# A change to a kernel

A Trainium2 kernel in raw Bass. Each change is traced through the code before it is run; then its result is given, and at the end why.

## The inputs

The reference program's inputs, by name, type and shape:

~~~text
x: float32 [8, 512, 256]
cond_256: float32 [8, 64]
L0_cond_q_right: float32 [4, 64]
L0_cond_spectral_gate: float32 [1, 1, 1, 64]
L0_ffn_W_in: float32 [256, 256]
L0_ffn_b_in: float32 [256]
L0_ffn_W_gate: float32 [256, 8]
L0_ffn_b_gate: float32 [8]
L0_ffn_W1: float32 [8, 256, 1024]
L0_ffn_b1: float32 [8, 1024]
L0_ffn_W2: float32 [8, 1024, 256]
L0_ffn_b2: float32 [8, 256]
L0_ffn_W_out: float32 [256, 256]
L0_ffn_b_out: float32 [256]
~~~

## The kernel

This version passes the check below. Parts that the changes do not touch are left out, as marked.

~~~python
import concourse.bass as bass
from concourse import mybir
from contextlib import ExitStack
def moe_program(nc, x, cond, q_right, gate, W_in, b_in, W_gate, b_gate, W1, b1, W2, b2, W_out, b_out, out):
    f32, f16, bf16, i32 = mybir.dt.float32, mybir.dt.float16, mybir.dt.bfloat16, mybir.dt.int32
    ALU, ACT, AX = mybir.AluOpType, mybir.ActivationFunctionType, mybir.AxisListType
    P = 128
    N, D = x.shape
    E, _, F = W1.shape
    KD, KF = D // P, F // P
    NT = N // P
    K = 2
    TS = 256
    H = TS // P
    NTILE = (K * N + E * (TS - 1)) // TS
    NA = NTILE * H
    CH = D // 4
    NCOND = cond.shape[0]
    XG = 4
    NG = NT // XG
    NP = NT // 2
    LG = 2
    LQ4 = 4
    LT = NT // LG
    zbuf = nc.dram_tensor("z_by_token", (N, 2 * D), f16, kind="Internal").ap()
    ybuf = nc.dram_tensor("y_by_choice", (K * N + NTILE * TS, D), f32, kind="Internal").ap()
    ctx = ExitStack()
    with ctx:
        def sb(name, shape, dt):
            return ctx.enter_context(nc.sbuf_tensor(name, shape, dt))
        def sem(name):
            return ctx.enter_context(nc.semaphore(name))
        bank = [ctx.enter_context(nc.psum_tensor(f"bank{i}", [P, 512], f32)) for i in range(8)]
        FB = [bank[i] for i in (0, 1, 6, 7)]
        XB = [bank[i] for i in (2, 3)]
        YB = [bank[i] for i in (4, 5)]
        LB = [bank[i] for i in (6, 7)]
        TB = [bank[i] for i in (2, 3)]
        ZB = [bank[i] for i in (0, 1, 4, 5)]
        w1s = sb("w1s", [P, E, 2, KD, F], f16)
        w2s = sb("w2s", [P, E, 2, KF, D], f16)
        ident = sb("ident", [P, P], f32)
        ident16 = sb("ident16", [P, P], f16)
        ones = sb("ones", [P, P], f32)
        ones16 = sb("ones16", [P, P], f16)
        ones3 = sb("ones3", [3, P], bf16)
        before = sb("before", [P, P], f16)
        mask = sb("mask", [P, CH], f32)
        iota_row = sb("iota_row", [P, P], f32)
        iota_e = sb("iota_e", [P, E], f32)
        t16 = sb("t16", [P, NT], f16)
        iota16 = sb("iota16", [P, P, 2], f16)
        widx = sb("widx", [P, K, 2], f32)
        dhalf = sb("dhalf", [P, 2 * K, NA], f32)
        dsum = sb("dsum", [P, NA], f32)
        pad_row = sb("pad_row", [P, NA], f32)
        scan_keep = sb("scan_keep", [P, E, NT], f32)
        qsrc = sb("qsrc", [P, 4 + NCOND + 1], f32)
        wgr = sb("wgr", [P, KD, E], f32)
        brow = sb("brow", [E * KF + KD, P], f32)
        bgr = sb("bgr", [1, E], f32)
        b2b = sb("b2b", [P, E, D], f32)
        boutb = sb("boutb", [P, D], f32)
        wout = sb("wout", [P, KD, D], f32)
        lq = sb("lq", [P, 4, 4], f32)
        rq = sb("rq", [P, 4, 4], f32)
        coef = sb("coef", [P, 4, 4], f32)
        ctmp = sb("ctmp", [P, 4, 4], f32)
        nrm = sb("nrm", [P, 8, 2], f32)
        qsq = sb("qsq", [P, 16], f32)
        wg = sb("wg", [P, KD, P // LQ4], f32)
        bT = sb("bT", [P, E * KF + KD], f32)
        bg = sb("bg", [P, E], f32)
        front1 = w1s[:, 1:E].bitcast(f32).rearrange("p e l k f -> p (e l k f)")
        front2 = w2s[:, 1:E].bitcast(f32).rearrange("p e l k f -> p (e l k f)")
        def cut1(at, n, pattern, **sizes):
            return front1[:, at:at + n].rearrange(pattern, **sizes)
        def cut2(at, n, pattern, **sizes):
            return front2[:, at:at + n].rearrange(pattern, **sizes)
# ... lines 80 to 91 left out
        TE = NT * E
# ... lines 93 to 98 left out
        mx = sb("mx", [P, 6, NT], f32)
        route = sb("route", [P, K, NT], f32)
        cnt = sb("cnt", [P, 8, E], f32)
        cnti = sb("cnti", [P, 2, E], i32)
# ... lines 103 to 112 left out
        src = sb("src", [P, 2, NA], i32)
        tile_e = sb("tile_e", [1, NTILE], i32)
        te = front2[0:1, 8192:8192 + 2 * NTILE * E].rearrange("p (s a e) -> p s a e", s=2, a=NTILE)
        zss = sb("zss", [P, NT // 2], f32)
        xmax = sb("xmax", [P, NG + 2], f32)
# ... lines 118 to 137 left out
        kk = sb("kk", [P, 6, E], f32)
        cbits = sb("cbits", [P, 3, 2, E], i32)
        b1p = sb("b1p", [P, E, KF], f32)
        b1sq = sb("b1sq", [P, E, KF], f32)
        zj = sb("zj", [P, 2 * D], bf16)
        RAW = KD * F
        region = sb("region", [P, (3 * KF + 2 * KD) * TS + 4 * H * D + 2 * RAW], f32)
        midf = region[:, 0:KF * TS].rearrange("p (b c) -> p b c", b=4)
        xs = region[:, KF * TS:(KF + 2 * KD) * TS].bitcast(f16).rearrange("p (s l k t) -> p s l k t", s=2, l=2, k=KD)
        xsr = region[:, KF * TS:(KF + 2 * KD) * TS].bitcast(f16).rearrange("p (s m t) -> p s m t", s=2, m=2 * KD)
        mids = region[:, (KF + 2 * KD) * TS:(3 * KF + 2 * KD) * TS].bitcast(f16).rearrange(
            "p (s l b c) -> p s l b c", s=2, l=2, b=4)
        RG = (3 * KF + 2 * KD) * TS
        gx = region[:, RG:RG + 2 * H * D].bitcast(f16).rearrange("p (s h d) -> p s h d", s=2, h=H)
        ysb = region[:, RG + 2 * H * D:RG + 4 * H * D].rearrange("p (s h d) -> p s h d", s=2, h=H)
        RR = RG + 4 * H * D
        raw1 = region[:, RR:RR + RAW].rearrange("p (k f) -> p k f", k=KD)
# ... lines 155 to 157 left out
        CT = 2
        NS = NT // CT
        SF = CT * K * D
        fin1 = w1s[:, 1:E].bitcast(f32).rearrange("p e l k f -> p (e l k f)")
        fin2 = w2s[:, 1:E].bitcast(f32).rearrange("p e l k f -> p (e l k f)")
        NF1 = (E - 1) * KD * F // SF
        def pairs(i):
            at = fin1[:, i * SF:(i + 1) * SF] if i < NF1 else fin2[:, (i - NF1) * SF:(i - NF1 + 1) * SF]
            return at.rearrange("p (t k d) -> p t k d", t=CT, k=K)
        ztok, y1r = (fin2[:, (NS - NF1 + i) * SF:(NS - NF1 + i + 1) * SF].rearrange(
            "p (s t d) -> p s t d", s=2, t=CT) for i in range(2))
        zt = fin2[:, (NS - NF1 + 2) * SF:(NS - NF1 + 3) * SF].rearrange("p (s t k c) -> p s t k c", s=2, t=CT, k=KD)
        XC = NT // 4
# ... lines 171 to 173 left out
        def residual(i):
            c, q = divmod(i, XC // CT)
            return xres[c][:, q * CT * D:(q + 1) * CT * D].rearrange("p (t d) -> p t d", t=CT)
# ... lines 177 to 230 left out
        s_mh, s_mq = sem("mid_high"), sem("mid_split")
        s_yp, s_ys = sem("y_product"), sem("y_ready")
        s_sc = [sem(f"rows_scattered{i}") for i in range(2)]
        s_yi = [sem(f"pairs_loaded{i}") for i in range(NS)]
        s_y1 = sem("first_choice_scaled")
        s_z = sem("choices_mixed")
# ... lines 237 to 248 left out
        def quarter(j, i):
            if i < 2:
                return raw1[:, i, :], w1s[:, j, 0, i, :], w1s[:, j, 1, i, :], s12[:, j, 0:1].bitcast(f32)
            k = slice((i - 2) * KF // 2, (i - 1) * KF // 2)
            return tuple(a.rearrange("p k d -> p (k d)") for a in (raw2[:, k], w2s[:, j, 0, k], w2s[:, j, 1, k])
                         ) + (s12[:, j, 1:2].bitcast(f32),)
        def later(i, n):
            return not isinstance(i, int) or i >= n
        GT = NT * P * K // TS // E
        def tiles(eng, step):
            for a in range(GT):
                step(a, a % 2, 0, a)
            with eng.Fori(1, E - 1) as g:
                for t in range(GT):
                    step(g * GT + t, t % 2, g, t)
            for a in range((E - 1) * GT, NTILE):
                step(a, a % 2, a // GT, a % GT)
        def combine(step):
            for i in range(NS):
                step(i, i % 2)
        XB0 = 30
        @block.sync
        def _(sp):
# ... lines 272 to 280 left out
            sp.dma_start(wgr[:], W_gate.rearrange("(k p) n -> p k n", p=P)).then_inc(s_small, 16)
            sp.dma_start(brow[0:E * KF, :], b1.rearrange("e (c p) -> (e c) p", p=P)).then_inc(s_small, 16)
            sp.dma_start(brow[E * KF:E * KF + KD, :], b_in.rearrange("(k p) -> k p", p=P)).then_inc(s_small, 16)
            sp.dma_start(bgr[:], b_gate.rearrange("(a e) -> a e", a=1)).then_inc(s_small, 16)
            for g in range(1, NG):
# ... lines 286 to 288 left out
            def load_w1(j):
                e = sp.value_load(order_i[0:1, j:j + 1], min_val=0, max_val=E - 1)
                if j:
                    sp.wait_ge(s_wl, 4 * j - 2)
                sp.dma_start(raw1[:], W1[bass.ds(e, 1)].rearrange("e (k p) f -> p (e k) f", p=P)).then_inc(s_w1, 16)
            def load_w2(j):
                e = sp.value_load(order_i[0:1, j:j + 1], min_val=0, max_val=E - 1)
                if j:
                    sp.wait_ge(s_wl, 4 * j)
                sp.dma_start(raw2[:], W2[bass.ds(e, 1)].rearrange("e (k p) f -> p (e k) f", p=P)).then_inc(s_w2, 16)
                sp.dma_start(b2b[:, j, :], b2[bass.ds(e, 1), :].rearrange("e d -> (e d)").partition_broadcast(P)
                             ).then_inc(s_w2, 16)
            def turn(a):
                sp.wait_ge(s_g[a % 2], 16 * H * ((a + 1) // 2))
                if a >= 2:
                    sp.wait_ge(s_mp, 4 * (a - 1))
                for h in range(H):
                    sp.dma_start(xsr[:, a % 2, :, h * P:(h + 1) * P], gx[:, a % 2, h, :], transpose=True
                                 ).then_inc(s_xd[a % 2], 16)
            def load_residual():
                sp.wait_ge(s_wl, 4 * E)
                sp.wait_ge(s_yp, N // TS + 1)
                for c in range(4):
                    sp.dma_start(xres[c].rearrange("p (t d) -> p t d", t=XC), x_t[:, c * XC:(c + 1) * XC, :]
                                 ).then_inc(s_xf[c], 16)
            def store_z(i):
                sp.wait_ge(s_zlo, i + 1)
                sp.dma_start(z_t[:, 2 * i:2 * i + 2, :], zst[:, i % 4].rearrange("p t l d -> p t (l d)")
                             ).then_inc(s_zst[i % 4], 16)
# ... lines 318 to 327 left out
            load_w2(1)
            for a in range(NTILE):
                if a + 2 < NTILE:
                    turn(a + 2)
                j = a // GT + 2
                if a % GT == 1 and j < E:
                    load_w1(j)
                if a % GT == 2 and j < E:
                    load_w2(j)
                if a == XB0 - 3:
                    load_residual()
            sp.wait_ge(s_sc[0], 16 * H * ((NTILE + 1) // 2))
            sp.wait_ge(s_sc[1], 16 * H * (NTILE // 2))
            for i in range(NS):
                sp.dma_start(pairs(i), y_t[:, i * CT:(i + 1) * CT]).then_inc(s_yi[i], 16)
            sp.wait_ge(s_st, 16 * NS)
        @block.gpsimd
        def _(pool):
            chain = [0]
            def link(ins):
                chain[0] += 1
                ins.then_inc(s_pc, 1)
                pool.wait_ge(s_pc, chain[0])
            g = nc.gpsimd
            link(g.memset(ident[:], 0.0))
# ... lines 353 to 366 left out
            g.memset(wg[:], 0.0)
            g.iota(iota_row[:], [[1, P]], base=0, channel_multiplier=0, allow_small_or_imprecise_dtypes=True)
            g.iota(iota_e[:], [[1, E]], base=-E, channel_multiplier=0, allow_small_or_imprecise_dtypes=True)
            g.iota(t16[:], [[0, 2], [P, NT // 2]], base=1, channel_multiplier=1, allow_small_or_imprecise_dtypes=True)
            g.iota(iota16[:], [[1, P], [0, 2]], base=0, channel_multiplier=0, allow_small_or_imprecise_dtypes=True)
            g.iota(widx[:], [[1, K], [K * N // 2, 2]], base=0, channel_multiplier=0,
                   allow_small_or_imprecise_dtypes=True)
            g.iota(pad_row[:], [[P, NA]], base=K * N + 2, channel_multiplier=1,
                   allow_small_or_imprecise_dtypes=True)
            link(g.memset(scan_keep[:], 1.0))
            g.memset(scan_keep[:, :, 0:1], 0.0).then_inc(s_const, 1)
            def table(j):
                e = pool.value_load(order_i[0:1, j:j + 1], min_val=0, max_val=E - 1)
                pool.wait_ge(s_s, j + 1)
                hx = hf[:, 0:1]
                u, low, k2, k3, k4, k5 = (kk[:, i, j:j + 1] for i in range(6))
                link(g.tensor_copy(h12[:, j, :], hw[:, j, :]))
                link(g.tensor_scalar(u, h12[:, j, 0:1], hx, None, ALU.add))
                link(g.tensor_scalar(low, u, hbr[:, 1, j:j + 1], 0.0, ALU.subtract, ALU.max))
                link(g.tensor_scalar(k2, low, hbr[:, 2, j:j + 1], -1.0, ALU.subtract, ALU.mult))
                link(g.tensor_scalar(k3, h12[:, j, 0:1], k2, hzf[:, 1:2], ALU.add, ALU.add))
                link(g.tensor_scalar(k4, h12[:, j, 1:2], k2, 127.0 - 77.0, ALU.subtract, ALU.add))
                link(g.tensor_scalar(k5, k2, 127.0, None, ALU.add))
                link(g.tensor_scalar(cbits[:, :, 0, j:j + 1], kk[:, 3:6, j:j + 1], 1.0, 254.0, ALU.max, ALU.min))
                link(g.tensor_scalar(cbits[:, :, 1, j:j + 1], cbits[:, :, 0, j:j + 1], float(1 << 23), None,
                                     ALU.mult))
                g.tensor_tensor(b1p[:, j, :], bT[:, 0:E * KF].rearrange("p (e c) -> p e c", e=E)[
                    :, bass.ds(e, 1), :].rearrange("p e c -> p (e c)"),
                    cbits[:, 2, 1, j:j + 1].bitcast(f32).to_broadcast([P, KF]), ALU.mult).then_inc(s_tab, 1)
            def gather(a):
                for h in range(H):
                    at = src[:, 1, a * H + h:a * H + h + 1]
                    g.indirect_dma_start(out=gx[:, a % 2, h, :], out_offset=None, in_=zbuf,
                                         in_offset=bass.IndirectOffsetOnAxis(ap=at, axis=0)
                                         ).then_inc(s_g[a % 2] if a else s_f[h], 16)
            def scatter(a):
                pool.wait_ge(s_ys, a + 1)
                for h in range(H):
                    at = dst[:, a * H + h:a * H + h + 1]
                    g.indirect_dma_start(out=ybuf, out_offset=bass.IndirectOffsetOnAxis(ap=at, axis=0),
                                         in_=ysb[:, a % 2, h, :], in_offset=None).then_inc(s_sc[a % 2], 16)
            pool.wait_ge(s_idx, 1)
            for q in range(4):
                pool.wait_ge(s_zst[q], 16 * (NT // 8))
            gather(0)
            gather(1)
            pool.wait_ge(s_ho, 1)
            table(0)
            for a in range(NTILE):
                if a + 2 < NTILE:
                    if a == 0:
                        pool.wait_ge(s_r0p, 1)
                    else:
                        pool.wait_ge(s_xd[a % 2], 16 * H * ((a + 1) // 2))
                    gather(a + 2)
                if a % GT == 2 and a // GT + 1 < E:
                    table(a // GT + 1)
                if a:
                    scatter(a - 1)
            scatter(NTILE - 1)
            for i in range(NS):
                pool.wait_ge(s_o, i + 1)
                pool.dma_start(out_t[:, i * CT:(i + 1) * CT, :], residual(i)).then_inc(s_st, 16)
        @block.scalar
        def _(act):
            s = nc.scalar
            act.wait_ge(s_n2, 1)
            s.activation(nrm[:, 1, :], nrm[:, 0, :], ACT.Sqrt).then_inc(s_root, 1)
            def copy_xt(i):
                act.wait_ge(s_xtp, i + 1)
                s.activation(xt_sb[:, i].rearrange("p t k c -> p (t k c)"), TB[i % 2][:], ACT.Copy
                             ).then_inc(s_xt, 1)
            def exp(g):
                act.wait_ge(s_ml, g + 1)
                t = slice(g * LT, (g + 1) * LT)
                s.activation(ex[:, t], dl[:, t], ACT.Exp).then_inc(s_exp, 1)
            def z_out(i):
                act.wait_ge(s_zpr, i + 1)
                if i >= 4:
                    act.wait_ge(s_zst[i % 4], 16 * (i // 4))
                s.activation(zst[:, i % 4, :, 0, :], ZB[i % 4][:].rearrange("p (t d) -> p t d", t=2), ACT.Copy,
                             scale=sx[:, 0:1].bitcast(f32)).then_inc(s_zc, 1)
            def z_squares(i):
                act.wait_ge(s_zc, i + 1)
                if i:
                    act.wait_ge(s_zsq, i)
                s.activation(zj[:].rearrange("p (t d) -> p t d", t=2), zst[:, i % 4, :, 0, :], ACT.Square,
                             accum_out=zss[:, i:i + 1]).then_inc(s_zsq, 1)
            def w1_squares(j):
                act.wait_ge(s_w1, 16 * (j + 1))
                s.activation(w1s[:, j, 0].rearrange("p k f -> p (k f)"), raw1.rearrange("p k f -> p (k f)"),
                             ACT.Square, accum_out=wss[:, 0:1]).then_inc(s_sq1, 1)
            def w2_squares(j):
                act.wait_ge(s_w2, 32 * (j + 1))
                s.activation(w2s[:, j, 0].rearrange("p k f -> p (k f)"), raw2.rearrange("p k f -> p (k f)"),
                             ACT.Square, accum_out=wss[:, 1:2]).then_inc(s_sq2, 1)
            def piece(j, i):
                act.wait_ge(s_s, j + 1)
                raw, high, _, scale = quarter(j, i)
                s.activation(high, raw, ACT.Copy, scale=scale).then_inc(s_wh, 1)
            def copy_logits(g):
                act.wait_ge(s_lgp, g + 1)
                s.activation(lgt[:, g], LB[g][:], ACT.Copy).then_inc(s_lgc, 1)
            for i in range(NP // 2):
                copy_xt(i)
            copy_logits(0)
            for i in range(NP // 2, NP):
                copy_xt(i)
                if i == 9:
                    act.wait_ge(s_we, 1)
                    s.activation(zj[:], weff.rearrange("p k d -> p (k d)"), ACT.Square,
                                 accum_out=bss[:, E + 1:E + 2]).then_inc(s_wsq, 1)
            exp(0)
            copy_logits(1)
            act.wait_ge(s_sx, 1)
            act.wait_ge(s_wsq, 1)
            z_out(0)
            exp(1)
# ... lines 485 to 492 left out
            for i in range(4):
                piece(0, i)
            act.wait_ge(s_te, 1)
            act.wait_ge(s_ho, 1)
            act.wait_ge(s_r0p, 1)
            s.activation(xsr[:, 0, 0:KD].rearrange("p m t -> p (m t)"), XB[0][:].bitcast(f16)[:, 0:KD * TS], ACT.Copy
                         ).then_inc(s_r0h, 1)
            def tile(a, par, j):
                r = act.value_load(tile_e[0:1, a:a + 1], min_val=0, max_val=E - 1)
                if a % GT == 0 and j < E:
                    act.wait_ge(s_tab, j + 1)
                for b in range(4):
                    act.wait_ge(s_mp, a * 4 + (b + 1))
                    if a:
                        act.wait_ge(s_mq, a * 4 + (b - 3))
                    for c in range(2):
                        f = 2 * b + c
                        m = s.activation(midf[:, b, c * TS:(c + 1) * TS], FB[b][:, c * TS:(c + 1) * TS], ACT.Relu,
                                         bias=b1p[:, bass.ds(r, 1), f:f + 1].rearrange("p e c -> p (e c)"),
                                         scale=cbits[:, 0, 1, bass.ds(r, 1)].bitcast(f32))
                    m.then_inc(s_mf, 1)
                if j + 1 < E:
                    if a % GT == 0:
                        w1_squares(j + 1)
                        w2_squares(j + 1)
                    if 0 < a % GT < 3:
                        for i in range(2):
                            piece(j + 1, 2 * (a % GT - 1) + i)
            for a in range(NTILE):
                tile(a, a % 2, a // GT)
            def copy_mix(i, par):
                act.wait_ge(s_zp, i + 1)
                if i >= 2:
                    act.wait_ge(s_op, i - 1)
                s.activation(zt[:, par].rearrange("p t k c -> p (t k c)"), bank[par][:], ACT.Copy).then_inc(s_zt, 1)
            def scale_first(i, par):
                act.wait_ge(s_yi[i], 16)
                if i >= 2:
                    act.wait_ge(s_z, i - 1)
                for t in range(CT):
                    m = s.activation(y1r[:, par, t, :], pairs(i)[:, t, 0, :], ACT.Copy,
                                     scale=route[:, 0, i * CT + t:i * CT + t + 1])
                m.then_inc(s_y1, 1)
                if i >= 1:
                    copy_mix(i - 1, 1 - par)
            combine(scale_first)
            copy_mix(NS - 1, (NS - 1) % 2)
        @block.vector
        def _(dve):
            v = nc.vector
            chain = [0]
            def link(ins):
                chain[0] += 1
                ins.then_inc(s_dc, 1)
                dve.wait_ge(s_dc, chain[0])
            def bc(ap, shape):
                return ap.to_broadcast(shape)
            dve.wait_ge(s_q, 16 * 6)
            link(v.tensor_tensor(qsq[:, 0:4 + NCOND], qsrc[:, 0:4 + NCOND], qsrc[:, 0:4 + NCOND], ALU.mult))
            v.tensor_reduce(nrm[:, 2, 0:1], qsq[:, 0:4], AX.X, ALU.add)
            link(v.tensor_reduce(nrm[:, 2, 1:2], qsq[:, 4:4 + NCOND], AX.X, ALU.add))
            v.tensor_scalar(nrm[:, 0, :], nrm[:, 2, :], 1e-8, None, ALU.add).then_inc(s_n2, 1)
            LQ = [[0, -1, -2, -3], [1, 0, -3, 2], [2, 3, 0, -1], [3, -2, 1, 0]]
            RQ = [[0, 1, 2, 3], [-1, 0, -3, 2], [-2, 3, 0, -1], [-3, -2, 1, 0]]
            for table, first, signs in ((lq, 4, LQ), (rq, 0, RQ)):
                for i in range(4):
                    for j in range(4):
                        q = signs[i][j]
                        last = v.tensor_scalar(table[:, i, j:j + 1], qsrc[:, first + abs(q):first + abs(q) + 1],
                                               -1.0 if q < 0 else 1.0, None, ALU.mult)
            last.then_inc(s_lr, 1)
            dve.wait_ge(s_lr, 1)
            for m in range(4):
# ... lines 566 to 587 left out
            dve.wait_ge(s_btp, 1)
            v.tensor_copy(bT[:], bank[7][:, 0:E * KF + KD]).then_inc(s_bt, 1)
            dve.wait_ge(s_bt, 1)
            v.tensor_copy(binrep[:], bc(bT[:, E * KF:E * KF + KD].unsqueeze(2), [P, KD, P])).then_inc(s_rep, 1)
            dve.wait_ge(s_win, 16 * 2)
            for q in range(3):
# ... lines 594 to 601 left out
            def powers(j, at):
                dve.wait_ge(s_sp, j + 1)
                link(v.tensor_copy(wn[:, j], at))
                link(v.tensor_scalar(hw[:, j], wn[:, j].bitcast(i32), 24, None, ALU.logical_shift_right))
                link(v.tensor_scalar(hk[:, j], hw[:, j], -1.0, 204.0, ALU.mult, ALU.add))
                v.tensor_scalar(s12[:, j], hk[:, j], 23, None, ALU.logical_shift_left).then_inc(s_s, 1)
                dve.wait_ge(s_s, j + 1)
            def piece(j, i):
                raw, high, low, scale = quarter(j, i)
                dve.wait_ge(s_wh, 4 * j + i + 1)
                v.scalar_tensor_tensor(low, raw, scale, high, ALU.mult, ALU.subtract).then_inc(s_wl, 1)
            link(v.tensor_tensor(b1sq[:].rearrange("p e c -> p (e c)"), bT[:, 0:E * KF], bT[:, 0:E * KF], ALU.mult))
            link(v.tensor_tensor(binsq[:], bT[:, E * KF:E * KF + KD], bT[:, E * KF:E * KF + KD], ALU.mult))
            v.tensor_reduce(bss[:, E:E + 1], binsq[:], AX.X, ALU.add)
            v.tensor_reduce(bss[:, 0:E], b1sq[:], AX.X, ALU.add).then_inc(s_bsq, 1)
            def x_max(g):
                dve.wait_ge(s_x[g], 16)
                v.tensor_reduce(xmax[:, g:g + 1], xin[:, g * XG:(g + 1) * XG].rearrange("p t d -> p (t d)"), AX.X,
                                ALU.max, apply_absolute_value=True).then_inc(s_xmx, 1)
            for g in range(2):
                x_max(g)
# ... lines 623 to 633 left out
            def x_top():
                dve.wait_ge(s_xm1, 1)
                v.tensor_reduce(xtop[:], bank[5][0:1, 0:P], AX.X, ALU.max).then_inc(s_xm2, 1)
            def z_scale():
                dve.wait_ge(s_xm3, 1)
                v.tensor_copy(sqo[:, 1:1 + E], bank[5][:, 256:256 + E])
                link(v.tensor_scalar(zbd[:, 0:1], bank[5][:, 192:193], 2.0 * D, None, ALU.mult))
                link(v.tensor_tensor(zbd[:, 1:2], zbd[:, 0:1], bank[5][:, 257 + E:258 + E], ALU.mult))
                link(v.scalar_tensor_tensor(zbd[:, 2:3], bank[5][:, 256 + E:257 + E], 2.0, zbd[:, 1:2], ALU.mult,
                                            ALU.add))
                link(v.tensor_scalar(hz[:], zbd[:, 2:3].bitcast(i32), 24, None, ALU.logical_shift_right))
                link(v.tensor_scalar(sx[:, 1:2], hz[:], -1.0, 204.0, ALU.mult, ALU.add))
                v.tensor_scalar(sx[:, 0:1], sx[:, 1:2], 23, None, ALU.logical_shift_left).then_inc(s_sx, 1)
                dve.wait_ge(s_sx, 1)
            def exponents():
                v.tensor_scalar(ho[:, 1:1 + E], sqo[:, 1:1 + E].bitcast(i32), 24, None, ALU.logical_shift_right)
                link(v.tensor_copy(hzf[:, 0:1], hz[:]))
                v.tensor_copy(hf[:, 1:1 + E], ho[:, 1:1 + E])
                v.tensor_scalar(hzf[:, 1:2], hzf[:, 0:1], 127.0 - 154.0, None, ALU.add)
                link(v.tensor_scalar(hzf[:, 2:3], hzf[:, 0:1], -77.0, None, ALU.add))
            def z_low(i):
                dve.wait_ge(s_zc, i + 1)
                for t in range(2):
                    last = v.scalar_tensor_tensor(zst[:, i % 4, t, 1, :], ZB[i % 4][:, t * D:(t + 1) * D],
                                                  sx[:, 0:1].bitcast(f32), zst[:, i % 4, t, 0, :], ALU.mult,
                                                  ALU.subtract)
                last.then_inc(s_zlo, 1)
# ... lines 661 to 665 left out
                def wide(i):
                    return bc(mx[:, i, t].unsqueeze(2), T3)
# ... lines 668 to 708 left out
            link(v.tensor_scalar(cnti[:, 0, :], incl[:, :, NT - 1], float(TS - 1), None, ALU.add))
            link(v.tensor_scalar(cnti[:, 1, :], cnti[:, 0, :], TS.bit_length() - 1, None, ALU.logical_shift_right))
            link(v.tensor_copy(cnt[:, 3, :], cnti[:, 1, :]))
            link(v.tensor_tensor(etmp[:], pre[:], bc(cnt[:, 3, :].unsqueeze(1), E8), ALU.mult))
            link(v.tensor_reduce(cnt[:, 4, :], etmp[:], AX.X, ALU.add))
            link(v.tensor_scalar(cnt[:, 5, :], cnt[:, 4, :], float(TS), None, ALU.mult))
            link(v.tensor_tensor(sv[:], sv[:], bc(cnt[:, 5, :].unsqueeze(2), [P, E, NT]), ALU.add))
            link(v.tensor_tensor(ohs[:], oh[:], bc(sv[:].rearrange("p e t -> p t e").unsqueeze(1), [P, K, NT, E]),
# ... lines 717 to 724 left out
            NB = NT // 2
# ... lines 726 to 738 left out
            link(v.tensor_tensor(cnt[:, 6, :], cnt[:, 4, :], cnt[:, 3, :], ALU.add))
            link(v.tensor_tensor(te[:, 0], bc(iota_row[0:1, 0:NTILE].unsqueeze(2), [1, NTILE, E]),
                                 bc(cnt[0:1, 6, :].unsqueeze(1), [1, NTILE, E]), ALU.is_ge))
            link(v.tensor_reduce(te[:, 1, :, 0], te[:, 0], AX.X, ALU.add))
            v.tensor_scalar(tile_e[:], te[:, 1, :, 0], float(E - 1), None, ALU.min).then_inc(s_te, 1)
            exponents()
            link(v.tensor_tensor(etmp[:], pick[:], bc(hf[:, 1:1 + E].unsqueeze(1), E8), ALU.mult))
# ... lines 746 to 777 left out
            link(v.tensor_scalar(mx[:, 3, :], mx[:, 2, :], 1.0, None, ALU.add))
            link(v.reciprocal(route[:, 0, :], mx[:, 3, :]))
            v.tensor_tensor(route[:, 1, :], route[:, 0, :], mx[:, 2, :], ALU.mult)
            def y_out(a, par):
                r = dve.value_load(tile_e[0:1, a:a + 1], min_val=0, max_val=E - 1)
                dve.wait_ge(s_yp, a + 1)
                if a >= 2:
                    dve.wait_ge(s_sc[par], a // 2 * (16 * H))
                for h in range(H):
                    last = v.scalar_tensor_tensor(ysb[:, par, h, :], YB[par][:, h * D:(h + 1) * D],
                                                  cbits[:, 1, 1, bass.ds(r, 1)].bitcast(f32),
                                                  b2b[:, bass.ds(r, 1), :].rearrange("p e d -> p (e d)"),
                                                  ALU.mult, ALU.add)
                last.then_inc(s_ys, 1)
            def tile(a, par, j):
                for b in range(4):
                    dve.wait_ge(s_mf, a * 4 + (b + 1))
                    v.tensor_copy(mids[:, par, 0, b, :], midf[:, b, :]).then_inc(s_mh, 1)
                    dve.wait_ge(s_mh, a * 4 + (b + 1))
                    v.tensor_tensor(mids[:, par, 1, b, :], midf[:, b, :], mids[:, par, 0, b, :],
                                    ALU.subtract).then_inc(s_mq, 1)
                    if b == 2 and a % GT == 1 and j + 1 < E:
                        powers(j + 1, XB[0][:, 0:2])
                if 0 < a % GT < 3 and j + 1 < E:
                    for i in range(2):
                        piece(j + 1, 2 * (a % GT - 1) + i)
                if a:
                    y_out(a - 1, 1 - par)
            def add_bias(i):
                c, q = divmod(i, NS // 4)
                if q == 0:
                    dve.wait_ge(s_xf[c], 16)
                v.tensor_tensor(residual(i), residual(i), bc(boutb[:].unsqueeze(1), [P, CT, D]), ALU.add
                                ).then_inc(s_xb, 1)
            dve.wait_ge(s_te, 1)
            dve.wait_ge(s_r0p, 1)
            v.tensor_copy(xsr[:, 0, KD:2 * KD].rearrange("p m t -> p (m t)"), XB[1][:].bitcast(f16)[:, 0:KD * TS]
                          ).then_inc(s_r0l, 1)
            dve.wait_ge(s_tab, 1)
            dve.wait_ge(s_late, 16 * 2)
            for a in range(NTILE):
                tile(a, a % 2, a // GT)
                for i in range(2 * (a - XB0), 2 * (a - XB0) + 2):
                    if 0 <= i < NS:
                        add_bias(i)
            y_out(NTILE - 1, 0)
            def finish(i, par):
                dve.wait_ge(s_op, i + 1)
                dve.wait_ge(s_xb, i + 1)
                v.tensor_tensor(residual(i), bank[2 + par][:].rearrange("p (t d) -> p t d", t=CT), residual(i),
                                ALU.add).then_inc(s_o, 1)
            def mix(i, par):
                dve.wait_ge(s_y1, i + 1)
                if i >= 2:
                    dve.wait_ge(s_zp, i - 1)
                for t in range(CT):
                    last = v.scalar_tensor_tensor(ztok[:, par, t, :], pairs(i)[:, t, 1, :],
                                                  route[:, 1, i * CT + t:i * CT + t + 1], y1r[:, par, t, :],
                                                  ALU.mult, ALU.add)
                last.then_inc(s_z, 1)
                if i >= 2:
                    finish(i - 2, par)
            combine(mix)
            finish(NS - 2, 0)
            finish(NS - 1, 1)
        @block.tensor
        def _(pe):
            mm, tr = nc.tensor.matmul, nc.tensor.transpose
            NR = E * KF + KD
            pe.wait_ge(s_const, 1)
            pe.wait_ge(s_small, 16 * 4)
            tr(bank[7][:, 0:NR], brow[:], ident[0:NR, 0:NR]).then_inc(s_btp, 1)
            def x_pair(i):
                g = 2 * i // XG
                pe.wait_ge(s_x[g], 16)
                if i >= 2:
                    pe.wait_ge(s_xt, i - 1)
                for t in range(2):
                    for k in range(KD):
                        last = tr(TB[i % 2][:, (t * KD + k) * P:(t * KD + k + 1) * P],
                                  xin[:, 2 * i + t, k * P:(k + 1) * P], ident[:])
                last.then_inc(s_xtp, 1)
            def logits_half(g):
                pe.wait_ge(s_xt, (g + 1) * NP // 2)
                for k in range(KD):
                    for q in range(LQ4):
                        t = g * LT + q * (LT // LQ4)
                        last = mm(LB[g][q * (P // LQ4):(q + 1) * (P // LQ4), :], wg[:, k, :],
                                  xt_t[:, t:t + LT // LQ4, k, :], start=(k == 0), stop=(k == KD - 1))
                last.then_inc(s_lgp, 1)
            def logits_t(g):
                pe.wait_ge(s_lgc, g + 1)
                for b in range(LT // LQ4):
                    last = tr(LB[g][:, b * P:(b + 1) * P], lgt[:, g, b * P:(b + 1) * P], ident[:])
                last.then_inc(s_lgt, 1)
            def z_pair(i):
                if i >= 4:
                    pe.wait_ge(s_zlo, i - 3)
                if i == 3:
                    pe.wait_ge(s_sx, 1)
                mm(ZB[i % 4][:], ones3[:], bin3[:], start=True, stop=False, skip_group_check=True)
                for t in range(2):
                    for k in range(KD):
                        last = mm(ZB[i % 4][:, t * D:(t + 1) * D], xt_sb[:, i, t, k, :], weff[:, k, :],
                                  start=False, stop=(k == KD - 1), skip_group_check=True)
                last.then_inc(s_zpr, 1)
            def rows_of_slots(k):
                pe.wait_ge(s_ohu, k + 1)
                pe.wait_ge(s_oh, k + 1)
                for t in range(NT):
                    half, i = divmod(t, NT // 2)
                    m = 2 * k + half
                    last = mm(bank[7][:, m * NA:(m + 1) * NA], ohb[:, k, t // 2, :, t % 2],
                              oha[:, k, t // 2, :, t % 2], start=(i == 0), stop=(i == NT // 2 - 1))
                last.then_inc(s_ohp, 1)
# ... lines 893 to 896 left out
            for ki in range(KD):
                for kj in range(KD):
                    mm(bank[1][:, ki * D:(ki + 1) * D], rt[:, kj, ki * P:(ki + 1) * P], winr[:, kj, :],
                       start=(kj == 0), stop=(kj == KD - 1))
            for kd in range(KD):
                for kj in range(KD):
                    last = mm(bank[6][:, kd * D:(kd + 1) * D], winr[:, kj, kd * P:(kd + 1) * P], rt[:, kj, :],
                              start=(kj == 0), stop=(kj == KD - 1))
            last.then_inc(s_wep, 1)
# ... lines 906 to 908 left out
            for ki in range(KD):
                for kd in range(KD):
                    mm(bank[7][:, 128 + ki * E:128 + (ki + 1) * E], wefft[:, kd, ki * P:(ki + 1) * P], wgr[:, kd, :],
                       start=(kd == 0), stop=(kd == KD - 1))
            pe.wait_ge(s_rep, 1)
            for kd in range(KD):
                mm(bank[7][:, 192:192 + E], binrep[:, kd, :], wgr[:, kd, :], start=(kd == 0), stop=False)
            mm(bank[7][:, 192:192 + E], ones[0:1, :], bgr[:], start=False, stop=True).then_inc(s_wgp, 1)
            for i in range(6, 8):
                x_pair(i)
            def norms(j, at):
                pe.wait_ge(s_sq1, j + 1)
                pe.wait_ge(s_sq2, j + 1)
                mm(at, ones[:], wss[:], start=True, stop=True).then_inc(s_sp, 1)
            pe.wait_ge(s_wg, 1)
            pe.wait_ge(s_b3, 1)
# ... lines 925 to 935 left out
            pe.wait_ge(s_wsq, 1)
            mm(bank[5][:, 256:256 + E + 2], ones[:], bss[:], start=True, stop=True)
            mm(bank[5][:, 192:193], ones[0:1, :], xtop[:], start=True, stop=True).then_inc(s_xm3, 1)
            z_pair(0)
            logits_t(1)
            for i in range(1, NP):
                z_pair(i)
                if i == 2:
                    pe.wait_ge(s_m, LG)
                    m_et = m16[:].rearrange("p e t -> p (e t)")
                    mm(TB[0][:, 0:E * NT], before[:], m_et, start=True, stop=True)
                    mm(TB[0][:, E * NT:2 * E * NT], ones16[:], m_et, start=True, stop=True).then_inc(s_rank, 1)
                if i == 11:
                    rows_of_slots(0)
                if i == 12:
                    norms(0, TB[1][:, 0:2])
                if i == 13:
                    rows_of_slots(1)
            pe.wait_ge(s_zn, 1)
            tr(LB[0][0:1, 0:P], zmax[:, 0:1], ident[:]).then_inc(s_zt1, 1)
            pe.wait_ge(s_zt2, 1)
            mm(LB[0][:, 0:1], ones[0:1, :], ztop[:], start=True, stop=True).then_inc(s_zm, 1)
            def w1_at(e, l, k, c):
                return w1s[:, bass.ds(e, 1), l, k, c * P:(c + 1) * P].rearrange("p e f -> p (e f)")
            def w2_at(e, l, c):
                return w2s[:, bass.ds(e, 1), l, c, :].rearrange("p e f -> p (e f)")
            def first_layer(a, par, e, count, rank=None):
                if isinstance(a, int) and a == 0:
                    pe.wait_ge(s_r0h, 1)
                    pe.wait_ge(s_r0l, 1)
                else:
                    pe.wait_ge(s_xd[par], count * (16 * H))
                for b in range(4):
                    if later(a, 1):
                        pe.wait_ge(s_mf, a * 4 + (b - 3))
                    for c in range(2):
                        o = FB[b][:, c * TS:(c + 1) * TS]
                        for k in range(KD):
                            w = w1_at(e, 0, k, 2 * b + c)
                            mm(o, w, xs[:, par, 0, k, :], start=(k == 0), stop=False)
                            mm(o, w, xs[:, par, 1, k, :], start=False, stop=False)
                            last = mm(o, w1_at(e, 1, k, 2 * b + c), xs[:, par, 0, k, :], start=False,
                                      stop=(k == KD - 1))
                    last.then_inc(s_mp, 1)
                    if b == 1 and rank is not None:
                        norms(rank, XB[0][:, 0:2])
            def second_layer(a, par, e):
                if later(a, 2):
                    pe.wait_ge(s_ys, a - 1)
                for b in range(4):
                    pe.wait_ge(s_mq, a * 4 + (b + 1))
                    for c in range(2):
                        f = 2 * b + c
                        for l, w in ((0, 0), (1, 0), (0, 1)):
                            for h in range(H):
                                last = mm(YB[par][:, h * D:(h + 1) * D],
                                          mids[:, par, l, b, c * TS + h * P:c * TS + (h + 1) * P], w2_at(e, w, f),
                                          start=(f == 0 and l == 0 and w == 0 and h == 0),
                                          stop=(f == KF - 1 and w == 1), skip_group_check=True)
                last.then_inc(s_yp, 1)
            def expert(a):
                return pe.value_load(tile_e[0:1, bass.ds(a, 1)], min_val=0, max_val=E - 1)
            def tile(a, par, g, t):
                e = expert(a)
                if t == 0 and (not isinstance(a, int) or g < E):
                    pe.wait_ge(s_wl, g * 4 + 4)
                split = not isinstance(a, int) or g + 1 < E
                first_layer(a, par, e, g * (GT // 2) + (t + 1) // 2, g + 1 if t == 1 and split else None)
                if later(a, 1):
                    last = expert(a - 1)
                    if t == 2 and split:
                        pe.wait_ge(s_s, g + 2)
                    second_layer(a - 1, 1 - par, last)
            pe.wait_ge(s_ho, 1)
            for h in range(H):
                pe.wait_ge(s_f[h], 16)
                for m in range(2 * KD):
                    at = m % KD * TS + h * P
                    last = tr(XB[m // KD][:].bitcast(f16)[:, at:at + P], gx[:, 0, h, m * P:(m + 1) * P], ident16[:])
            last.then_inc(s_r0p, 1)
            pe.wait_ge(s_te, 1)
            tiles(pe, tile)
            second_layer(NTILE - 1, 0, expert(NTILE - 1))
            def project(i, par):
                pe.wait_ge(s_zt, i + 1)
                if i >= 2:
                    pe.wait_ge(s_o, i - 1)
                for t in range(CT):
                    for k in range(KD):
                        last = mm(bank[2 + par][:, t * D:(t + 1) * D], zt[:, par, t, k, :], wout[:, k, :],
                                  start=(k == 0), stop=(k == KD - 1))
                last.then_inc(s_op, 1)
            def mix_t(i, par):
                pe.wait_ge(s_z, i + 1)
                if i >= 2:
                    pe.wait_ge(s_zt, i - 1)
                for t in range(CT):
                    for k in range(KD):
                        last = tr(bank[par][:, (t * KD + k) * P:(t * KD + k + 1) * P],
                                  ztok[:, par, t, k * P:(k + 1) * P], ident[:])
                last.then_inc(s_zp, 1)
                if i >= 1:
                    project(i - 1, 1 - par)
            combine(mix_t)
            project(NS - 1, (NS - 1) % 2)
_ARGS = ['x', 'cond_256', 'L0_cond_q_right', 'L0_cond_spectral_gate', 'L0_ffn_W_in', 'L0_ffn_b_in', 'L0_ffn_W_gate',
         'L0_ffn_b_gate', 'L0_ffn_W1', 'L0_ffn_b1', 'L0_ffn_W2', 'L0_ffn_b2', 'L0_ffn_W_out', 'L0_ffn_b_out']
def kernel(**inputs):
    import numpy as _np
    import concourse.bacc as _bacc
    from concourse import mybir as _mybir
    from concourse.bass_utils import run_bass_kernel_spmd as _run
    nc = _bacc.Bacc("TRN2", target_bir_lowering=False, num_devices=1)
    arrays, args = {}, []
    for name in _ARGS:
        a = _np.ascontiguousarray(inputs[name])
        if name == 'x':
            a = a.reshape(-1, a.shape[-1])
        if name == 'L0_cond_spectral_gate':
            a = a.reshape(1, -1)
        arrays[f"in_{name}"] = a
        args.append(nc.dram_tensor(f"in_{name}", a.shape, _mybir.dt.from_np(a.dtype), kind="ExternalInput").ap())
    shape = _np.shape(inputs['x'])
    out = nc.dram_tensor("out_0", (shape[0] * shape[1], shape[2]), _mybir.dt.float32, kind="ExternalOutput").ap()
    moe_program(nc, *args, out)
    r = _run(nc, [arrays], core_ids=[0])
    return r.results[0]["out_0"].reshape(shape)
~~~

## The check

Each version is built for the chip and then run in the instruction-level simulator with its race detector on. The run must end, and the outputs must be finite and agree with the reference within bounds. A version can fail by a data race, a semaphore race, a deadlock, NaN or inf, wrong values, a read of memory that it has not written, or a refusal by the build. The simulator fills memory that was never written with NaN and refuses most reads of bytes that still belong to an earlier tile.

## Change 1, to the kernel above

~~~diff
--- before.py
+++ after.py
@@ -400,8 +400,8 @@
                                          in_offset=bass.IndirectOffsetOnAxis(ap=at, axis=0)
                                          ).then_inc(s_g[a % 2] if a else s_f[h], 16)
             def scatter(a):
-                pool.wait_ge(s_ys, a + 1)
                 for h in range(H):
+                    pool.wait_ge(s_ys, a + 1 + h * (a == NTILE - 1))
                     at = dst[:, a * H + h:a * H + h + 1]
                     g.indirect_dma_start(out=ybuf, out_offset=bass.IndirectOffsetOnAxis(ap=at, axis=0),
                                          in_=ysb[:, a % 2, h, :], in_offset=None).then_inc(s_sc[a % 2], 16)
@@ -528,11 +528,10 @@
             def scale_first(i, par):
                 act.wait_ge(s_yi[i], 16)
                 if i >= 2:
-                    act.wait_ge(s_z, i - 1)
+                    act.wait_ge(s_z, (i - 1) * CT)
                 for t in range(CT):
-                    m = s.activation(y1r[:, par, t, :], pairs(i)[:, t, 0, :], ACT.Copy,
-                                     scale=route[:, 0, i * CT + t:i * CT + t + 1])
-                m.then_inc(s_y1, 1)
+                    s.activation(y1r[:, par, t, :], pairs(i)[:, t, 0, :], ACT.Copy,
+                                 scale=route[:, 0, i * CT + t:i * CT + t + 1]).then_inc(s_y1, 1)
                 if i >= 1:
                     copy_mix(i - 1, 1 - par)
             combine(scale_first)
@@ -820,21 +819,27 @@
                 for i in range(2 * (a - XB0), 2 * (a - XB0) + 2):
                     if 0 <= i < NS:
                         add_bias(i)
-            y_out(NTILE - 1, 0)
+            r = dve.value_load(tile_e[0:1, NTILE - 1:NTILE], min_val=0, max_val=E - 1)
+            dve.wait_ge(s_sc[0], NTILE // 2 * (16 * H))
+            for h in range(H):
+                dve.wait_ge(s_yp, NTILE + h)
+                v.scalar_tensor_tensor(ysb[:, 0, h, :], YB[0][:, h * D:(h + 1) * D],
+                                       cbits[:, 1, 1, bass.ds(r, 1)].bitcast(f32),
+                                       b2b[:, bass.ds(r, 1), :].rearrange("p e d -> p (e d)"), ALU.mult, ALU.add
+                                       ).then_inc(s_ys, 1)
             def finish(i, par):
                 dve.wait_ge(s_op, i + 1)
                 dve.wait_ge(s_xb, i + 1)
                 v.tensor_tensor(residual(i), bank[2 + par][:].rearrange("p (t d) -> p t d", t=CT), residual(i),
                                 ALU.add).then_inc(s_o, 1)
             def mix(i, par):
-                dve.wait_ge(s_y1, i + 1)
                 if i >= 2:
                     dve.wait_ge(s_zp, i - 1)
                 for t in range(CT):
-                    last = v.scalar_tensor_tensor(ztok[:, par, t, :], pairs(i)[:, t, 1, :],
+                    dve.wait_ge(s_y1, i * CT + t + 1)
+                    v.scalar_tensor_tensor(ztok[:, par, t, :], pairs(i)[:, t, 1, :],
                                                   route[:, 1, i * CT + t:i * CT + t + 1], y1r[:, par, t, :],
-                                                  ALU.mult, ALU.add)
-                last.then_inc(s_z, 1)
+                                                  ALU.mult, ALU.add).then_inc(s_z, 1)
                 if i >= 2:
                     finish(i - 2, par)
             combine(mix)
@@ -979,6 +984,18 @@
                     last.then_inc(s_mp, 1)
                     if b == 1 and rank is not None:
                         norms(rank, XB[0][:, 0:2])
+            def last_rows(e):
+                pe.wait_ge(s_ys, NTILE - 2)
+                pe.wait_ge(s_mq, NTILE * 4)
+                for h in range(H):
+                    for f in range(KF):
+                        b, c = divmod(f, 2)
+                        for l, w in ((0, 0), (1, 0), (0, 1)):
+                            last = mm(YB[0][:, h * D:(h + 1) * D],
+                                      mids[:, 0, l, b, c * TS + h * P:c * TS + (h + 1) * P], w2_at(e, w, f),
+                                      start=(f == 0 and l == 0 and w == 0 and h == 0),
+                                      stop=(f == KF - 1 and w == 1), skip_group_check=True)
+                    last.then_inc(s_yp, 1)
             def second_layer(a, par, e):
                 if later(a, 2):
                     pe.wait_ge(s_ys, a - 1)
@@ -1015,7 +1032,7 @@
             last.then_inc(s_r0p, 1)
             pe.wait_ge(s_te, 1)
             tiles(pe, tile)
-            second_layer(NTILE - 1, 0, expert(NTILE - 1))
+            last_rows(expert(NTILE - 1))
             def project(i, par):
                 pe.wait_ge(s_zt, i + 1)
                 if i >= 2:
@@ -1026,10 +1043,10 @@
                                   start=(k == 0), stop=(k == KD - 1))
                 last.then_inc(s_op, 1)
             def mix_t(i, par):
-                pe.wait_ge(s_z, i + 1)
                 if i >= 2:
                     pe.wait_ge(s_zt, i - 1)
                 for t in range(CT):
+                    pe.wait_ge(s_z, i * CT + t + 1)
                     for k in range(KD):
                         last = tr(bank[par][:, (t * KD + k) * P:(t * KD + k + 1) * P],
                                   ztok[:, par, t, k * P:(k + 1) * P], ident[:])
~~~

### Trace

**Step 1. The hunks, in order.**
- `scatter`: the `s_ys` wait moves inside the `h` loop and gains `h * (a == NTILE - 1)`. It guards `ysb[:, a % 2, h, :]` as a DMA source.
- `scale_first`: the `s_z` target becomes `(i - 1) * CT`, and `s_y1` rises once per `t`. It touches `y1r`.
- End of the vector tile loop: `y_out(NTILE - 1, 0)` is written out, with `s_yp` waited per `h` and `s_ys` raised per `h`. It reads `YB[0]` and writes `ysb[:, 0]`.
- `mix`: `s_y1` is waited per `t`, and `s_z` raised per `t`. It touches `ztok`.
- New `last_rows`: matmuls into `YB[0]` with `h` outermost and `s_yp` raised per `h`.
- The call `second_layer(NTILE - 1, 0, ...)` becomes `last_rows(...)`.
- `mix_t`: `s_z` is waited per `t`.

**Step 2. Sizes.** `YB[par][:, h * D:(h + 1) * D]` with H = TS // P = 2 sits in a tensor of 512 fp32 columns, and `ZB[i % 4][:]` viewed as `(t d)` with t=2 makes D = 256. CT = 2. `y_out(NTILE - 1, 0)` in the old code puts the last tile at parity 0, so NTILE is odd. With N=4096 and E=8, NTILE = (8192 + 2040) // 256 = 39, GT = 4, NT = 32 and NS = 16. These are used below.

**Step 3. Does the scatter count match `s_ys`?** For a=0 both halves wait for 1, and for a=20 both wait for 21; `y_out` raises once per tile after both halves, on its last instruction. For a=38, h=0 waits 39 and h=1 waits 40. The vector engine has raised 38 by `y_out(37)`, then 39 and 40 in the unrolled tail. Only the vector engine raises `s_ys`, in queue order, so each target names one increment. The other waiter, `second_layer` with `a - 1`, stays at 36 or less. The counts close.

**Step 4. Did the unrolled tail keep the slot wait?** The old line gave `a // 2 * (16 * H)` at a=38, which is 19 × 32. The new `NTILE // 2 * (16 * H)` is also 19 × 32. Parity-0 tiles 0, 2, ..., 36 are 19 scatters, so the wait means all earlier sources from `ysb[:, 0]` are drained. `tile_e` is loaded by the same slice as before; operands and dtypes are those of `y_out`. This agrees.

**Step 5. Can the tail hang?** `last_rows` waits `s_ys >= NTILE - 2` = 37, met by `y_out(36)`, which runs in the vector engine's tile 37. It waits `s_mq >= 156`, met at b=3 of tile 38. The vector engine runs `y_out(37)` after that and needs `s_yp >= 38`, raised by `second_layer(37)`, which PE issues in its own tile 38 before `last_rows`. The tail then waits 39 and 40, the two raises of `last_rows`. No cycle appears.

**Step 6. Accumulation flags in `last_rows`.** The first matmul, f=0, l=0, w=0, h=0, has `start` and clears the written bits of the whole bank. The h=0 group covers columns 0 to 255 in 24 matmuls (if KF = 8, as four blocks of two imply). The first h=1 matmul has no `start`, but columns 256 to 511 have clear bits, so it overwrites, as the Trainium skill's PSUM page states. Values come out right: clearing never recurs between the halves. The order of f equals b, c from `divmod(f, 2)`, so the operands match the old ones.

**Step 7. Who touches bank 4 while h=1 is being computed?** `YB[0]` is `bank[4]`. PE raises `s_yp` to 39 on the last h=0 matmul and goes straight on to

`last = mm(YB[0][:, h * D:(h + 1) * D], ...`

with h=1, and no wait stands between the two passes. The vector engine has

`dve.wait_ge(s_yp, NTILE + h)`

which for h=0 lets go at 39, followed by `v.scalar_tensor_tensor(ysb[:, 0, h, :], YB[0][:, h * D:(h + 1) * D], ...`. That reads bank 4, columns 0 to 255, all 128 partitions. PE is at that time writing bank 4, columns 256 to 511, all 128 partitions. The columns are disjoint; is that enough? The PSUM page says it is not: a PE write and a VectorE access to one bank and one 32-partition quadrant collide even at disjoint columns, the hardware does not arbitrate, and the rule is to guard by bank and quadrant. Here all four quadrants coincide.

**Step 8. Could some other line separate them?** PE would need a wait on `s_ys` reaching 39 before h=1, and `last_rows` waits only on 37, ahead of the loop. The vector engine would need `s_yp` at 40 before h=0. The `s_sc[0]` wait covers the scatters through tile 36 only. Nor does timing help: 24 matmuls of 256 columns follow the raise, roughly 2.5 µs at the warm rate, while the 256-element vector read begins as soon as 39 arrives, unless it is late on `s_sc[0]`. So the accesses are unordered on every schedule and overlap on the usual one. The old `second_layer` raised `s_yp` only after all of both halves, so this conflict is new.

**Step 9. The combine loop.** `scale_first` at i=2 waits `s_z >= 2`, both halves of pair 0; at i=15 it waits 28, pairs 0 to 13. That frees `y1r[:, par]`. `mix` at i, t waits `s_y1 >= 2i + t + 1`, the increment of exactly that ScalarE write: 1, 2 for i=0 and 31, 32 for i=15. `ztok` reuse still has `s_zp >= i - 1`.

**Step 10. `mix_t`.** It waits `s_z >= 2i + t + 1`, so it transposes `ztok[:, par, t]` after that half is written. `bank[par]` is freed by `s_zt >= i - 1`, and its only reader, `copy_mix`, waits `s_zp`, raised after both halves. No split read of banks 0 or 1 arises. Is there a hang? `mix` no longer waits for y1 first, but its `s_zp` wait concerns pair i-2, which does not depend on pair i. This part holds.

**Step 11. Weighing.** Semaphore counts, flags, slot reuse and the combine handshake hold. One fault remains: during the last tile the vector engine reads the first half of bank 4 while PE writes its second half, with no ordering between them. A numerical failure is not expected ahead of it, since the columns are disjoint. The forecast is that the race detector will report a PSUM bank conflict between the h=1 matmuls of `last_rows` and the h=0 `scalar_tensor_tensor`.

Verdict before the run: it fails with a data race (chance of passing: 9 in 100).

### Result

The version failed with a data race.

~~~text
PsumBankConflict: PSUM bank conflict (core 0): DVE READ(bank4) and the earlier PE WRITE(bank4) both use PSUM bank 4, partitions 0-31, and nothing orders them: the earlier instruction is PE instruction #4013 and engine DVE is only synchronized with PE instructions through #3991.
Prior Instruction I-15450 :  PE Matmult out=[dt.float32@bank4_set+256:[[512, 128], [1, 256]]] in=[dt.float16@w2s_set:R[PE_tmp_15418][[32768, 128], [1, 256]], dt.float16@region_set+8064:[[26624, 128], [1, 128]]] start_tensor_calc=False stop_tensor_calc=False tile_size=(128, 128) tile_position=(0, 0) 
Current Instruction I-7032 : DVE TensorScalarPtr out=[dt.float32@region_set+8192:[[13312, 128], [1, 256]]] in=[dt.float32@bank4_set:[[512, 128], [1, 256]], dt.float32@cbits_set:R[DVE_tmp_7037][[48, 128], [1, 1]], dt.float32@b2b_set:R[DVE_tmp_7043][[2048, 128], [1, 256]]] op0=AluOpType.mult reverse0=False op1=AluOpType.add reverse1=False apply_transpose=False is_tensor_scalar_addr=False is_scalar_tensor_tensor=True is_tensor_tensor_scan=False negate_second_output=False  update:S[y_ready]++1
~~~

## Trying a fix

Steps 7 and 8 found it: PE #4013 is an h=1 matmul at `bank4_set+256`; DVE's h=0 read of bank 4 is synchronized only through #3991. A repair needs order or separate banks. `XB[1]` is free after `s_r0l`; waiting on that read would undo the overlap.

~~~diff
--- before.py
+++ after.py
@@ -824,5 +824,5 @@
             for h in range(H):
                 dve.wait_ge(s_yp, NTILE + h)
-                v.scalar_tensor_tensor(ysb[:, 0, h, :], YB[0][:, h * D:(h + 1) * D],
+                v.scalar_tensor_tensor(ysb[:, 0, h, :], (YB[0], XB[1])[h][:, h * D:(h + 1) * D],
                                        cbits[:, 1, 1, bass.ds(r, 1)].bitcast(f32),
                                        b2b[:, bass.ds(r, 1), :].rearrange("p e d -> p (e d)"), ALU.mult, ALU.add
@@ -992,7 +992,7 @@
                         b, c = divmod(f, 2)
                         for l, w in ((0, 0), (1, 0), (0, 1)):
-                            last = mm(YB[0][:, h * D:(h + 1) * D],
+                            last = mm((YB[0], XB[1])[h][:, h * D:(h + 1) * D],
                                       mids[:, 0, l, b, c * TS + h * P:c * TS + (h + 1) * P], w2_at(e, w, f),
-                                      start=(f == 0 and l == 0 and w == 0 and h == 0),
+                                      start=(f == 0 and l == 0 and w == 0),
                                       stop=(f == KF - 1 and w == 1), skip_group_check=True)
                     last.then_inc(s_yp, 1)
~~~

The halves now use banks 4 and 3, so the h=0 read meets no PE write. Each bank is now given its own `start`. Bank 3 was last read before `s_r0l`, which PE awaited; `project(1)` rewrites it only after `s_z`, raised after the DVE tail. Semaphore counts are unchanged. The remaining risk is a second fault in the combine loop that the first one hid, though its per-half counts agree. Chance of passing: 90 in 100.

The patched version passed the check.

The pass confirms that separate banks cure the fault: the h=1 matmuls may still run beside the h=0 read, now in banks 4 and 3, and no wait is added. The split of the last tile is kept whole, at the price of bank 3 for its second half. The run does not test the combine hunks alone, and the patched version was not run on a chip. The printed lines show no second place to mend.

## Why change 1 failed

The deciding rule is in the Trainium skill's PSUM page: two engines may not use one bank and 32-partition quadrant at once, even at disjoint columns. Before the change, one `s_yp` raise after both halves kept the read behind every matmul of the tile. A run on a chip could go wrong too: the page records an error status and wrong data in such collisions (this kernel on a chip: not run).

The trace in hindsight. The forecast was right, and steps 7 and 8 decided it. The message bears out that the two accesses are unordered; "overlap on the usual one" in step 8 is an estimate from timing that the run does not measure.

Step 3 misses a waiter on `s_ys`: it calls `second_layer` the other waiter, while `last_rows` also waits on it, at `NTILE - 2`, which step 5 does count.

Step 2 took N=4096 and E=8, which the input list gives; the message's `cbits` row of 48 elements, 3 * 2 * E, also gives E = 8. The semaphore values for the last tiles in steps 3 to 8, and those for i=15 in step 9, rest on those sizes. Steps 9 and 10, on the combine loop, are supported by the pass of the patched version, which leaves that loop as the change made it.

To carry over. When a change lets a reader start on part of a PSUM tile while the matmuls for the rest still run, check that the parts lie in different banks or quadrants; disjoint columns of one bank are not enough.
